# A change to a kernel

A Trainium2 kernel in raw Bass. Each change is traced through the code before it is run; then its result is given, and at the end why.

## The inputs

The reference program's inputs, by name, type and shape:

~~~text
r_dense: float32 [2048, 13]
r_sparse_idx: int32 [2048, 26]
L0_rec_emb_tables: float32 [26, 12500, 64]
L0_rec_dw1: float32 [13, 64]
L0_rec_db1: float32 [64]
L0_rec_dw2: float32 [64, 64]
L0_rec_db2: float32 [64]
L0_rec_ow1: float32 [2079, 512]
L0_rec_ob1: float32 [512]
L0_rec_ow2: float32 [512, 256]
L0_rec_ob2: float32 [256]
L0_rec_ow3: float32 [256, 128]
L0_rec_ob3: float32 [128]
L0_rec_ow4: float32 [128, 1]
L0_rec_ob4: float32 [1]
~~~

## The kernel

This version passes the check below.

~~~python
from contextlib import ExitStack
import numpy as np
import concourse.bass as bass
from concourse import mybir
F32 = mybir.dt.float32
I32 = mybir.dt.int32
U32 = mybir.dt.uint32
U8 = mybir.dt.uint8
ALU = mybir.AluOpType
ACT = mybir.ActivationFunctionType
P = 128
GROUPS = [(0, 4), (4, 8), (8, 12), (12, 13)]
SP_TILES = [2, 4, 5, 7, 8, 10, 12, 13, 15]
ROW_TILES = SP_TILES
SP_ROWS = 32
BATCHES = [(0, 4), (4, 8), (8, 12), (12, 14), (14, 15), (15, 16)]
LAST = BATCHES[-1][0]
LAST_GROUPS = [(0, 4), (4, 8), (8, 10), (10, 12), (12, 13)]
def kernel_body(
    nc: bass.Bass,
    dense_t: bass.AP,
    idx: bass.AP,
    first: bass.AP,
    row_idx: bass.AP,
    table: bass.AP,
    dw1: bass.AP,
    dw2: bass.AP,
    ow1: bass.AP,
    ow1_pairs: bass.AP,
    ow2: bass.AP,
    ow3: bass.AP,
    ow4: bass.AP,
    biases: bass.AP,
    ident: bass.AP,
    out: bass.AP,
    V: int,
):
    ND, B = dense_t.shape
    D = dw1.shape[1]
    H1, H2, H3 = ow1.shape[1], ow2.shape[1], ow3.shape[1]
    TILES = B // P
    ROW_BYTES = 4 * D
    NF = idx.shape[2]
    NP = NF // 2
    SLOTS = NF + 1
    NDELTA = (SLOTS - 1) // 2
    NPAIR = SLOTS * NDELTA
    QUAD = 32
    PC = 3
    PR = ow1_pairs.shape[0] // PC
    M1, M2 = H1 // P, H2 // P
    CHUNK = 512
    RING = 4
    NG = len(GROUPS)
    N = max(b - a for a, b in BATCHES) * P
    SETS = P // QUAD
    HALF = QUAD // 2
    GCOLS = SETS * SLOTS
    assert PR * PC >= NPAIR + 1 and PR <= P and 2 * D == P and H3 == P and H1 == CHUNK and GROUPS[-1][1] == NP
    assert TILES == BATCHES[-1][1] == 16
    with ExitStack() as ctx:
        def sb(name, shape, dt=F32):
            return ctx.enter_context(nc.sbuf_tensor(name, shape, dt))
        def psum(name, shape):
            return ctx.enter_context(nc.psum_tensor(name, shape, F32))
        def sem(name):
            return ctx.enter_context(nc.semaphore(name))
        tr_ps = psum("tr_ps", [P, 2, CHUNK])
        gram_ps = psum("gram_ps", [P, SETS, CHUNK])
        l1_ps = [psum(f"l1_ps{i}", [P, CHUNK]) for i in range(2)]
        first_sb = sb("first_sb", [P, 2, NF], I32)
        idx_raw = sb("idx_raw", [P, TILES, NF], I32)
        wrap = sb("wrap", [P, TILES, NF])
        idx_f = sb("idx_f", [P, TILES, NF])
        rows = sb("rows", [P, TILES, NF], U32)
        row_raw = sb("row_raw", [len(ROW_TILES), P], I32)
        row_wrap = sb("row_wrap", [len(ROW_TILES), P])
        row_f = sb("row_f", [len(ROW_TILES), P])
        row_n = sb("row_n", [len(ROW_TILES), P])
        row_of = sb("row_of", [len(ROW_TILES), P], I32)
        row_pair = sb("row_pair", [P, len(ROW_TILES), 2 * D])
        emb = sb("emb", [P, RING, NP, 2 * D])
        feat = [sb(f"feat{i}", [P, NP, P]) for i in range(2)]
        slots = [sb(f"slots{i}", [P, HALF, SETS, QUAD]) for i in range(2)]
        gram_c = sb("gram_c", [P, QUAD, SLOTS])
        gram_b = [sb(f"gram_b{i}", [P, SLOTS + NDELTA, QUAD]) for i in range(2)]
        pairs_b = [sb(f"pairs_b{i}", [P, PC * PR]) for i in range(2)]
        pairs = [sb(f"pairs{i}", [PR, PC, P]) for i in range(2)]
        dense_sb = sb("dense_sb", [ND, B])
        dense_h = sb("dense_h", [D, B])
        dense_e = sb("dense_e", [D, B])
        dw1_sb = sb("dw1_sb", [ND, D])
        dw2_sb = sb("dw2_sb", [D, D])
        w1_sb = sb("w1_sb", [P, NP, H1])
        w1d_sb = sb("w1d_sb", [D, H1])
        w1p_sb = sb("w1p_sb", [PR, PC, H1])
        w2_sb = sb("w2_sb", [P, M1, H2])
        w3_sb = sb("w3_sb", [P, M2, H3])
        w4_sb = sb("w4_sb", [P, 1])
        bias_sb = sb("bias_sb", [P, 6])
        ident_sb = sb("ident_sb", [P, P])
        h1 = [sb(f"h1_{i}", [P, H1]) for i in range(2)]
        h1t = [sb(f"h1t{i}", [P, M1, N]) for i in range(2)]
        h2 = sb("h2", [P, M2, N])
        h3 = sb("h3", [P, N])
        y = sb("y", [1, B])
        OB2, OB3, DB1, DB2, OB4 = 0, M2, M2 + 1, M2 + 2, M2 + 3
        first_in = sem("first_in")
        idx_in = sem("idx_in")
        dense_w_in = sem("dense_w_in")
        ident_in = sem("ident_in")
        w1_in = [sem(f"w1_in{n}") for n in range(NG)]
        w1x_in = sem("w1x_in")
        w234_in = sem("w234_in")
        gathered = [[sem(f"gathered{r}_{n}") for n in range(NG)] for r in range(RING)]
        row_gathered = [sem(f"row_gathered{i}") for i in range(len(ROW_TILES))]
        row_idx_in = sem("row_idx_in")
        row_step = sem("row_step")
        last_gathered = [sem(f"last_gathered{i}") for i in range(2)]
        out_stored = sem("out_stored")
        idx_step = sem("idx_step")
        rows_in = sem("rows_in")
        consts_in = sem("consts_in")
        dense1_done = sem("dense1_done")
        dense2_done = sem("dense2_done")
        dense_h_ready = sem("dense_h_ready")
        dense_e_ready = sem("dense_e_ready")
        transposed = sem("transposed")
        feat_act = sem("feat_act")
        feat_dve = sem("feat_dve")
        dense_slot = sem("dense_slot")
        slots_act = sem("slots_act")
        slots_dve = sem("slots_dve")
        gram_done = sem("gram_done")
        gram_act = sem("gram_act")
        gram_dve = sem("gram_dve")
        gram_turned = sem("gram_turned")
        gram_ext = sem("gram_ext")
        pairs_picked = sem("pairs_picked")
        pairs_turned = sem("pairs_turned")
        pairs_in = sem("pairs_in")
        l1_done = sem("l1_done")
        h1_ready = sem("h1_ready")
        h1_turned = sem("h1_turned")
        h1t_ready = sem("h1t_ready")
        l2_done = sem("l2_done")
        l3_done = sem("l3_done")
        l4_done = sem("l4_done")
        upper_out = sem("upper_out")
        last_picked = sem("last_picked")
        last_ext = sem("last_ext")
        last_l1 = sem("last_l1")
        last_h1 = sem("last_h1")
        last_l2 = sem("last_l2")
        last_h2 = sem("last_h2")
        last_l3 = sem("last_l3")
        last_h3 = sem("last_h3")
        last_l4 = sem("last_l4")
        last_y = sem("last_y")
        table_bytes = table.bitcast(U8).rearrange("(o v) d -> o (v d)", o=1)
        w1_dram = ow1[D:D + NP * P, :].rearrange("(k p) n -> p k n", p=P)
        def row_numbers(engine, first, count):
            i, p = divmod(first, P)
            return nc.values_load_multi_w_load_instructions(
                row_of[i:i + 1, p:p + count], engines=[engine], min_val=0, max_val=(NF * V - 1) * ROW_BYTES,
                skip_runtime_bounds_check_because="DVE clamps every row number")[1]
        block = ctx.enter_context(nc.Block())
        def end_stage(t):
            if 4 <= t < 12:
                return divmod(t - 4, 4)
            return {12: (2, 0), 13: (2, 2), 14: (3, 2)}.get(t)
        def mid_stages(t):
            return {13: [(2, 1)], 14: [(2, 3), (3, 0), (3, 1)]}.get(t, [])
        def groups(t):
            return LAST_GROUPS if t == LAST else GROUPS
        def out_count(stage):
            return 4 * stage[0] + stage[1] + 1
        def upper_ps(b, s):
            if b == 3 and s < 2:
                return gram_ps[:, 2 + s, :]
            if b == 4:
                return l1_ps[0][:] if s == 1 else gram_ps[:, 3, :]
            return tr_ps[:, 1, :]
        def last_ps(s):
            return l1_ps[0][:] if s == 1 else tr_ps[:, 0 if s == 2 else 1, :]
        def upper_cols(b):
            return (BATCHES[b][1] - BATCHES[b][0]) * P
        @block.sync
        def _(sp):
            sp.dma_start(first_sb[:], first).then_inc(first_in, 16)
            sp.dma_start(ident_sb[:], ident).then_inc(ident_in, 16)
            for n, (a, b) in enumerate(GROUPS):
                sp.dma_start(w1_sb[:, a:b, :], w1_dram[:, a:b, :]).then_inc(w1_in[n], 16)
            sp.dma_start(w1d_sb[:], ow1[0:D, :]).then_inc(w1x_in, 16)
            sp.dma_start(w1p_sb[:], ow1_pairs.rearrange("(c r) n -> r c n", r=PR)).then_inc(w1x_in, 16)
            sp.wait_ge(row_step, 4)
            for i in range(len(SP_TILES)):
                for p in range(0, P, SP_ROWS):
                    r = row_numbers(mybir.EngineType.SP, i * P + p, SP_ROWS)
                    for k in range(SP_ROWS):
                        sp.dma_start(row_pair[p + k:p + k + 1, i, D:2 * D].bitcast(U8),
                                     table_bytes[:, bass.ds(r[k], ROW_BYTES)]).then_inc(row_gathered[i], 16)
            for b, (a, e) in enumerate(BATCHES):
                if a == LAST:
                    sp.wait_ge(last_y, 1)
                else:
                    sp.wait_ge(upper_out, 4 * b + 4)
                sp.dma_start(out[a * P:e * P, :].rearrange("b o -> o b"), y[:, a * P:e * P]).then_inc(out_stored, 16)
            sp.wait_ge(out_stored, 16 * len(BATCHES))
        @block.gpsimd
        def _(pool):
            for t in range(TILES):
                pool.wait_ge(rows_in, min(t, 1) + 1)
                if t >= 1:
                    pool.wait_ge(transposed, (t - 1) * NG + 1)
                for n, (a, b) in enumerate(GROUPS):
                    by_row = n == NG - 1 and t in ROW_TILES
                    for c in range(2 * a, 2 * b - by_row):
                        home = row_pair[:, ROW_TILES.index(t)] if by_row else emb[:, t % RING, c // 2]
                        pool.indirect_dma_start(
                            out=home[:, c % 2 * D:(c % 2 + 1) * D], out_offset=None, in_=table,
                            in_offset=bass.IndirectOffsetOnAxis(ap=rows[:, t, c:c + 1], axis=0),
                        ).then_inc(last_gathered[(c // 2 - a) // 2] if t == LAST and n == 2 else gathered[t % RING][n], 16)
        @block.vector
        def _(dve):
            step = 0
            for a, b in ((0, 1), (1, TILES)):
                if a == 0:
                    dve.wait_ge(first_in, 16)
                    r = first_sb[:, 1:2, :]
                else:
                    dve.wait_ge(idx_in, 16)
                    r = idx_raw[:, a:b, :]
                w, f = wrap[:, a:b, :], idx_f[:, a:b, :]
                base = first_sb[:, 0:1, :].to_broadcast([P, b - a, NF])
                nc.vector.tensor_scalar(w, r, 0.0, float(V), ALU.is_lt, ALU.mult).then_inc(idx_step, 1)
                dve.wait_ge(idx_step, step + 1)
                nc.vector.scalar_tensor_tensor(out=f, in0=r, scalar=float(-V), in1=w,
                                               op0=ALU.max, op1=ALU.add).then_inc(idx_step, 1)
                dve.wait_ge(idx_step, step + 2)
                nc.vector.scalar_tensor_tensor(out=rows[:, a:b, :], in0=f, scalar=float(V - 1), in1=base,
                                               op0=ALU.min, op1=ALU.add).then_inc(rows_in, 1)
                step += 2
            dve.wait_ge(row_idx_in, 16)
            nc.vector.tensor_scalar(row_wrap[:], row_raw[:], 0.0, float(V), ALU.is_lt, ALU.mult).then_inc(row_step, 1)
            dve.wait_ge(row_step, 1)
            nc.vector.scalar_tensor_tensor(out=row_f[:], in0=row_raw[:], scalar=float(-V), in1=row_wrap[:],
                                           op0=ALU.max, op1=ALU.add).then_inc(row_step, 1)
            dve.wait_ge(row_step, 2)
            nc.vector.tensor_scalar(row_n[:], row_f[:], float(V - 1), float((NF - 1) * V),
                                    ALU.min, ALU.add).then_inc(row_step, 1)
            dve.wait_ge(row_step, 3)
            nc.vector.tensor_single_scalar(row_of[:], row_n[:], float(ROW_BYTES), ALU.mult).then_inc(row_step, 1)
            for i in range(2):
                nc.vector.memset(slots[i][:, :, :, SLOTS:QUAD], 0.0).then_inc(consts_in, 1)
                nc.vector.memset(pairs_b[i][:, NPAIR:NPAIR + 1], 1.0).then_inc(consts_in, 1)
                nc.vector.memset(pairs_b[i][:, NPAIR + 1:PC * PR], 0.0).then_inc(consts_in, 1)
            dve.wait_ge(dense_w_in, 4 * 16)
            def evac_features(t, n):
                a, b = groups(t)[n]
                src = tr_ps[:, n % 2, 0:(b - a) * P].rearrange("p (k c) -> p k c", c=P)
                dve.wait_ge(transposed, t * NG + n + 1)
                nc.vector.tensor_copy(feat[t % 2][:, a:b, :], src).then_inc(feat_dve, 1)
            def group_slots(t, n):
                a, b = groups(t)[n]
                dve.wait_ge(transposed, t * NG + n + 1)
                for half, base in ((0, a), (1, NP + a)):
                    src = tr_ps[half * D:(half + 1) * D, n % 2, 0:(b - a) * P].rearrange(
                        "p (k c h j) -> p h j c k", k=b - a, h=2, j=HALF)
                    for h in range(2):
                        last = nc.vector.tensor_copy(slots[t % 2][h * D:(h + 1) * D, :, :, base:base + b - a], src[:, h])
                last.then_inc(slots_dve, 1)
            def pairs_copy(t):
                dve.wait_ge(pairs_turned, t + 1)
                nc.vector.tensor_copy(pairs[t % 2][:], tr_ps[0:PR, 0, 0:PC * P].rearrange(
                    "p (c b) -> p c b", b=P)).then_inc(pairs_in, 1)
            def hidden1_turn(t):
                dve.wait_ge(h1_turned, t + 1)
                b = sum(t >= e for _, e in BATCHES)
                c = (t - BATCHES[b][0]) * P
                nc.vector.tensor_copy(h1t[b % 2][:, :, c:c + P],
                                      l1_ps[t % 2][:].rearrange("p (m b) -> p m b", b=P)).then_inc(h1t_ready, 1)
            def gram_copies(t, half):
                dve.wait_ge(gram_done, 2 * t + half + 1)
                if half == 0 and t >= 1:
                    dve.wait_ge(gram_turned, t)
                for q in (2, 3):
                    rows_q = slice(q * QUAD, (q + 1) * QUAD)
                    src = gram_ps[rows_q, :, 0:SETS * GCOLS].rearrange(
                        "p (h k) (r c g) -> p h k r c g", h=2, r=SETS, c=SETS)[:, :, :, :, q, :]
                    dst = gram_c[rows_q].rearrange("p (h w k r) g -> p h w k r g", h=2, w=2, k=2)[:, :, half]
                    last = nc.vector.tensor_copy(dst, src)
                last.then_inc(gram_dve, 1)
            def turn_gram(t):
                dve.wait_ge(gram_act, 2 * t + 2)
                dve.wait_ge(gram_dve, 2 * t + 2)
                if t >= 2:
                    dve.wait_ge(pairs_picked, t - 1)
                nc.vector.transpose(gram_b[t % 2][:, 0:SLOTS, :],
                                    gram_c[:].rearrange("p i g -> p g i")).then_inc(gram_turned, 1)
            def hidden2(b):
                n = upper_cols(b)
                dve.wait_ge(l2_done, 2 * b + 2)
                nc.vector.tensor_scalar(h2[:, 1, 0:n], upper_ps(b, 1)[:, 0:n], bias_sb[:, OB2 + 1:OB2 + 2], 0.0,
                                        ALU.add, ALU.max).then_inc(upper_out, 1)
            def turn_last_gram():
                dve.wait_ge(gram_done, 2 * LAST + 1)
                src = gram_ps[:, 0:2, :].rearrange("p k (j g) -> p g (k j)", g=QUAD)[:, 0:SLOTS, :]
                nc.vector.transpose(gram_b[LAST % 2][:, 0:SLOTS, :], src).then_inc(gram_turned, 1)
            def pick_high_pairs():
                g = gram_b[LAST % 2]
                dve.wait_ge(gram_turned, LAST + 1)
                nc.vector.tensor_copy(g[:, SLOTS:SLOTS + NDELTA, SLOTS - NDELTA:SLOTS],
                                      g[:, 0:NDELTA, SLOTS - NDELTA:SLOTS]).then_inc(last_ext, 1)
                dve.wait_ge(last_ext, 1)
                flat = g[:].rearrange("p g f -> p (g f)")
                n = NDELTA + 1
                src = bass.AP(tensor=flat.tensor, offset=flat.offset + QUAD + n * (QUAD + 1),
                              ap=[flat.ap[0], [QUAD + 1, SLOTS - n], [QUAD, NDELTA]])
                nc.vector.tensor_copy(pairs_b[LAST % 2][:, n * NDELTA:NPAIR].rearrange("p (s d) -> p s d", d=NDELTA),
                                      src).then_inc(last_picked, 1)
            def last_hidden2():
                dve.wait_ge(last_l2, 2)
                nc.vector.tensor_scalar(h2[:, 1, 0:P], last_ps(1)[:, 0:P], bias_sb[:, OB2 + 1:OB2 + 2], 0.0,
                                        ALU.add, ALU.max).then_inc(last_h2, 1)
            for t in range(LAST):
                if t >= 1:
                    gram_copies(t - 1, 0)
                    if end_stage(t - 1) and end_stage(t - 1)[1] == 1:
                        hidden2(end_stage(t - 1)[0])
                    gram_copies(t - 1, 1)
                    turn_gram(t - 1)
                    pairs_copy(t - 1)
                evac_features(t, 1)
                group_slots(t, 1)
                if t >= 1:
                    hidden1_turn(t - 1)
                for b, s in mid_stages(t):
                    if s == 1:
                        hidden2(b)
                evac_features(t, 3)
                group_slots(t, 3)
            gram_copies(14, 0)
            gram_copies(14, 1)
            turn_gram(14)
            pairs_copy(14)
            evac_features(15, 1)
            group_slots(15, 1)
            hidden1_turn(14)
            hidden2(4)
            evac_features(15, 3)
            group_slots(15, 3)
            group_slots(15, 4)
            evac_features(15, 4)
            turn_last_gram()
            pick_high_pairs()
            pairs_copy(15)
            last_hidden2()
        @block.scalar
        def _(act):
            act.dma_start(idx_raw[:], idx).then_inc(idx_in, 16)
            act.dma_start(bias_sb[:], biases).then_inc(dense_w_in, 16)
            act.dma_start(dense_sb[:], dense_t).then_inc(dense_w_in, 16)
            act.dma_start(dw1_sb[:], dw1).then_inc(dense_w_in, 16)
            act.dma_start(dw2_sb[:], dw2).then_inc(dense_w_in, 16)
            act.dma_start(row_raw[:], row_idx).then_inc(row_idx_in, 16)
            act.wait_ge(dense_w_in, 4 * 16)
            for c in range(B // CHUNK):
                cols = slice(c * CHUNK, (c + 1) * CHUNK)
                act.wait_ge(dense1_done, c + 1)
                nc.scalar.activation(dense_h[:, cols], gram_ps[0:D, c, :], ACT.Relu,
                                     bias=bias_sb[0:D, DB1:DB1 + 1]).then_inc(dense_h_ready, 1)
            for c in range(B // CHUNK):
                cols = slice(c * CHUNK, (c + 1) * CHUNK)
                act.wait_ge(dense2_done, c + 1)
                nc.scalar.activation(dense_e[:, cols], gram_ps[0:D, c, :], ACT.Relu,
                                     bias=bias_sb[0:D, DB2:DB2 + 1]).then_inc(dense_e_ready, 1)
            act.wait_ge(dense_e_ready, B // CHUNK)
            def evac_features(t, n):
                a, b = groups(t)[n]
                src = tr_ps[:, n % 2, 0:(b - a) * P].rearrange("p (k c) -> p k c", c=P)
                act.wait_ge(transposed, t * NG + n + 1)
                nc.scalar.copy(feat[t % 2][:, a:b, :], src).then_inc(feat_act, 1)
            def group_slots(t, n):
                a, b = groups(t)[n]
                for half, base in ((0, a), (1, NP + a)):
                    src = tr_ps[half * D:(half + 1) * D, n % 2, 0:(b - a) * P].rearrange(
                        "p (k c h j) -> p h j c k", k=b - a, h=2, j=HALF)
                    for h in range(2):
                        last = nc.scalar.copy(slots[t % 2][h * D:(h + 1) * D, :, :, base:base + b - a], src[:, h])
                last.then_inc(slots_act, 1)
            def gram_copies(t, half):
                act.wait_ge(gram_done, 2 * t + half + 1)
                if half == 0 and t >= 1:
                    act.wait_ge(gram_turned, t)
                for q in (0, 1):
                    rows_q = slice(q * QUAD, (q + 1) * QUAD)
                    src = gram_ps[rows_q, :, 0:SETS * GCOLS].rearrange(
                        "p (h k) (r c g) -> p h k r c g", h=2, r=SETS, c=SETS)[:, :, :, :, q, :]
                    dst = gram_c[rows_q].rearrange("p (h w k r) g -> p h w k r g", h=2, w=2, k=2)[:, :, half]
                    last = nc.scalar.copy(dst, src)
                last.then_inc(gram_act, 1)
            def pick_pairs(t):
                act.wait_ge(gram_turned, t + 1)
                g = gram_b[t % 2]
                nc.scalar.copy(g[:, SLOTS:SLOTS + NDELTA, SLOTS - NDELTA:SLOTS],
                               g[:, 0:NDELTA, SLOTS - NDELTA:SLOTS]).then_inc(gram_ext, 1)
                act.wait_ge(gram_ext, t + 1)
                flat = g[:].rearrange("p g f -> p (g f)")
                src = bass.AP(tensor=flat.tensor, offset=flat.offset + QUAD,
                              ap=[flat.ap[0], [QUAD + 1, SLOTS], [QUAD, NDELTA]])
                nc.scalar.copy(pairs_b[t % 2][:, 0:NPAIR].rearrange("p (s d) -> p s d", d=NDELTA), src).then_inc(
                    pairs_picked, 1)
            def hidden1(t):
                act.wait_ge(l1_done, t + 1)
                nc.scalar.activation(h1[t % 2][:], l1_ps[t % 2][:], ACT.Relu).then_inc(h1_ready, 1)
            def hidden2(b):
                n = upper_cols(b)
                act.wait_ge(l2_done, 2 * b + 1)
                nc.scalar.activation(h2[:, 0, 0:n], upper_ps(b, 0)[:, 0:n], ACT.Relu,
                                     bias=bias_sb[:, OB2:OB2 + 1]).then_inc(upper_out, 1)
            def hidden3(b):
                n = upper_cols(b)
                act.wait_ge(l3_done, b + 1)
                nc.scalar.activation(h3[:, 0:n], upper_ps(b, 2)[:, 0:n], ACT.Relu,
                                     bias=bias_sb[:, OB3:OB3 + 1]).then_inc(upper_out, 1)
            def result(b):
                n, c = upper_cols(b), BATCHES[b][0] * P
                act.wait_ge(l4_done, b + 1)
                nc.scalar.activation(y[0:1, c:c + n], upper_ps(b, 3)[0:1, 0:n], ACT.Identity,
                                     bias=bias_sb[0:1, OB4:OB4 + 1]).then_inc(upper_out, 1)
            def dense_slots(t):
                src = dense_e[:, t * P:(t + 1) * P].rearrange("p (c h j) -> p h j c", h=2, j=HALF)
                for h in range(2):
                    last = nc.scalar.copy(slots[t % 2][h * D:(h + 1) * D, :, :, NF], src[:, h])
                last.then_inc(dense_slot, 1)
            def upper_act(b, s):
                if s == 0:
                    hidden2(b)
                elif s == 2:
                    hidden3(b)
                elif s == 3:
                    result(b)
            def pick_low_pairs():
                act.wait_ge(gram_turned, LAST + 1)
                flat = gram_b[LAST % 2][:].rearrange("p g f -> p (g f)")
                n = NDELTA + 1
                src = bass.AP(tensor=flat.tensor, offset=flat.offset + QUAD,
                              ap=[flat.ap[0], [QUAD + 1, n], [QUAD, NDELTA]])
                nc.scalar.copy(pairs_b[LAST % 2][:, 0:n * NDELTA].rearrange("p (s d) -> p s d", d=NDELTA),
                               src).then_inc(last_picked, 1)
            def last_hidden1(part):
                m = slice(2 * part, 2 * part + 2)
                act.wait_ge(last_l1, part + 1)
                src = (l1_ps[LAST % 2][:, 0:2 * P], gram_ps[:, 2, 0:2 * P])[part].rearrange("p (m b) -> p m b", b=P)
                nc.scalar.activation(h1t[1][:, m, 0:P], src, ACT.Relu).then_inc(last_h1, 1)
            def last_hidden2():
                act.wait_ge(last_l2, 1)
                nc.scalar.activation(h2[:, 0, 0:P], last_ps(0)[:, 0:P], ACT.Relu,
                                     bias=bias_sb[:, OB2:OB2 + 1]).then_inc(last_h2, 1)
            def last_hidden3():
                act.wait_ge(last_l3, 1)
                nc.scalar.activation(h3[:, 0:P], last_ps(2)[:, 0:P], ACT.Relu,
                                     bias=bias_sb[:, OB3:OB3 + 1]).then_inc(last_h3, 1)
            def last_result():
                act.wait_ge(last_l4, 1)
                nc.scalar.activation(y[0:1, LAST * P:B], last_ps(3)[0:1, 0:P], ACT.Identity,
                                     bias=bias_sb[0:1, OB4:OB4 + 1]).then_inc(last_y, 1)
            for t in range(LAST):
                if t >= 1:
                    gram_copies(t - 1, 0)
                    if end_stage(t - 1):
                        upper_act(*end_stage(t - 1))
                    gram_copies(t - 1, 1)
                evac_features(t, 0)
                group_slots(t, 0)
                if t >= 1:
                    pick_pairs(t - 1)
                    hidden1(t - 1)
                dense_slots(t)
                if t == 0:
                    act.dma_start(w2_sb[:], ow2.rearrange("(k p) n -> p k n", p=P)).then_inc(w234_in, 16)
                    act.dma_start(w3_sb[:], ow3.rearrange("(k p) n -> p k n", p=P)).then_inc(w234_in, 16)
                    act.dma_start(w4_sb[:], ow4).then_inc(w234_in, 16)
                for stage in mid_stages(t):
                    upper_act(*stage)
                evac_features(t, 2)
                group_slots(t, 2)
            gram_copies(14, 0)
            hidden3(3)
            gram_copies(14, 1)
            result(3)
            evac_features(15, 0)
            group_slots(15, 0)
            pick_pairs(14)
            hidden1(14)
            dense_slots(15)
            hidden2(4)
            evac_features(15, 2)
            group_slots(15, 2)
            hidden3(4)
            result(4)
            pick_low_pairs()
            last_hidden1(0)
            last_hidden1(1)
            last_hidden2()
            last_hidden3()
            last_result()
        @block.tensor
        def _(pe):
            pe.addr_align(256, offset=34)
            pe.wait_ge(dense_w_in, 4 * 16)
            for c in range(B // CHUNK):
                nc.tensor.matmul(gram_ps[0:D, c, :], dw1_sb[:], dense_sb[:, c * CHUNK:(c + 1) * CHUNK],
                                 start=True, stop=True).then_inc(dense1_done, 1)
            for c in range(B // CHUNK):
                pe.wait_ge(dense_h_ready, c + 1)
                nc.tensor.matmul(gram_ps[0:D, c, :], dw2_sb[:], dense_h[:, c * CHUNK:(c + 1) * CHUNK],
                                 start=True, stop=True).then_inc(dense2_done, 1)
            pe.wait_ge(ident_in, 16)
            pe.wait_ge(consts_in, 6)
            pe.wait_ge(dense_e_ready, B // CHUNK)
            def transposes(t, n):
                a, b = GROUPS[n]
                if 2 * t + n // 2 > 0:
                    pe.wait_ge((slots_act, slots_dve)[n % 2], 2 * t + n // 2)
                if n == 1 and t >= 1 and end_stage(t - 1):
                    pe.wait_ge(upper_out, out_count(end_stage(t - 1)))
                if n == 2 and t >= 1:
                    pe.wait_ge(pairs_in, t)
                if n == 3 and mid_stages(t):
                    pe.wait_ge(upper_out, out_count(mid_stages(t)[0]))
                fewer = [u for u in ROW_TILES if u % RING == t % RING and u <= t and n == NG - 1]
                pe.wait_ge(gathered[t % RING][n], (t // RING + 1) * 32 * (b - a) - 16 * len(fewer))
                if t in fewer:
                    pe.wait_ge(row_gathered[ROW_TILES.index(t)], 16 * P)
                for k in range(a, b):
                    home = row_pair[:, ROW_TILES.index(t), :] if t in fewer else emb[:, t % RING, k, :]
                    last = nc.tensor.transpose(tr_ps[:, n % 2, (k - a) * P:(k - a + 1) * P], home, ident_sb[:])
                last.then_inc(transposed, 1)
            def last_transposes(n):
                a, b = LAST_GROUPS[n]
                if n in (2, 3):
                    pe.wait_ge(last_gathered[n - 2], 32 * (b - a))
                else:
                    pe.wait_ge(gathered[LAST % RING][3], (LAST // RING + 1) * 32 - 16 * len(
                        [u for u in ROW_TILES if u % RING == LAST % RING]))
                    pe.wait_ge(row_gathered[ROW_TILES.index(LAST)], 16 * P)
                for k in range(a, b):
                    home = row_pair[:, ROW_TILES.index(LAST), :] if n == 4 else emb[:, LAST % RING, k, :]
                    last = nc.tensor.transpose(tr_ps[:, n % 2, (k - a) * P:(k - a + 1) * P], home, ident_sb[:])
                last.then_inc(transposed, 1)
            def turn_pairs(t, evacuated):
                pe.wait_ge(slots_act, evacuated)
                if t == LAST:
                    pe.wait_ge(feat_dve, 2 * LAST + 3)
                    pe.wait_ge(last_picked, 2)
                else:
                    pe.wait_ge(pairs_picked, t + 1)
                for c in range(PC):
                    mm = nc.tensor.transpose(tr_ps[0:PR, 0, c * P:(c + 1) * P],
                                             pairs_b[t % 2][:, c * PR:(c + 1) * PR], ident_sb[:])
                mm.then_inc(pairs_turned, 1)
            def gram(t, half):
                if half == 0:
                    pe.wait_ge(dense_slot, t + 1)
                    pe.wait_ge(slots_act, 2 * t + 2)
                    pe.wait_ge(slots_dve, 2 * t + 2)
                    if t == 14:
                        pe.wait_ge(upper_out, out_count((3, 1)))
                if 2 * t + half > 0:
                    pe.wait_ge(gram_act, 2 * t + half)
                    pe.wait_ge(gram_dve, 2 * t + half)
                for j in range(half * HALF // 2, (half + 1) * HALF // 2):
                    for h in range(2):
                        x = slots[t % 2][h * D:(h + 1) * D, j]
                        bank, r = 2 * h + j // SETS % 2, j % SETS
                        mm = nc.tensor.matmul(gram_ps[:, bank, r * GCOLS:(r + 1) * GCOLS],
                                              x.rearrange("p c f -> p (c f)"), x[:, :, 0:SLOTS],
                                              start=True, stop=True)
                mm.then_inc(gram_done, 1)
            def features1(t, a, b):
                for n in range(a, b):
                    if n == 0:
                        if t == 0:
                            pe.wait_ge(w1x_in, 32)
                            for w in w1_in:
                                pe.wait_ge(w, 16)
                        if t >= 2:
                            pe.wait_ge(h1t_ready, t - 1)
                        nc.tensor.matmul(l1_ps[t % 2][:], dense_e[:, t * P:(t + 1) * P], w1d_sb[:],
                                         start=True, stop=False)
                    else:
                        if n in (1, 9):
                            pe.wait_ge(feat_act, 2 * t + 1 + n // 9)
                        if n in (5, 13):
                            pe.wait_ge(feat_dve, 2 * t + 1 + n // 13)
                        nc.tensor.matmul(l1_ps[t % 2][:], feat[t % 2][:, n - 1, :], w1_sb[:, n - 1, :],
                                         start=False, stop=False)
            def pairs1(t):
                pe.wait_ge(pairs_in, t + 1)
                for c in range(PC):
                    mm = nc.tensor.matmul(l1_ps[t % 2][:], pairs[t % 2][:, c, :], w1p_sb[:, c, :],
                                          start=False, stop=c == PC - 1)
                mm.then_inc(l1_done, 1)
            def turn_hidden1(t):
                pe.wait_ge(h1_ready, t + 1)
                for m in range(M1):
                    mm = nc.tensor.transpose(l1_ps[t % 2][:, m * P:(m + 1) * P], h1[t % 2][:, m * P:(m + 1) * P],
                                             ident_sb[:])
                mm.then_inc(h1_turned, 1)
            def upper(b, s, evacuated):
                n = upper_cols(b)
                pe.wait_ge(slots_dve, evacuated)
                if b + s > 0 and (b, s) not in ((3, 1), (4, 1)):
                    pe.wait_ge(upper_out, 4 * b + s)
                if (b, s) == (3, 0):
                    pe.wait_ge(gram_act, 2 * 13 + 2)
                    pe.wait_ge(gram_dve, 2 * 13 + 2)
                if s == 0:
                    pe.wait_ge(h1t_ready, BATCHES[b][1])
                    if b == 0:
                        pe.wait_ge(w234_in, 48)
                if s in (0, 1):
                    for k in range(M1):
                        mm = nc.tensor.matmul(upper_ps(b, s)[:, 0:n], w2_sb[:, k, s * P:(s + 1) * P], h1t[b % 2][:, k, 0:n],
                                              start=(k == 0), stop=(k == M1 - 1))
                    mm.then_inc(l2_done, 1)
                elif s == 2:
                    for k in range(M2):
                        mm = nc.tensor.matmul(upper_ps(b, s)[:, 0:n], w3_sb[:, k, :], h2[:, k, 0:n],
                                              start=(k == 0), stop=(k == M2 - 1))
                    mm.then_inc(l3_done, 1)
                else:
                    nc.tensor.matmul(upper_ps(b, s)[0:1, 0:n], w4_sb[:], h3[:, 0:n], start=True, stop=True).then_inc(l4_done, 1)
            def last_gram():
                pe.wait_ge(slots_dve, 2 * LAST + 3)
                for j in range(HALF):
                    for c in range(SETS):
                        for h in range(2):
                            x = slots[LAST % 2][h * D:(h + 1) * D, j, c]
                            mm = nc.tensor.matmul(gram_ps[c * QUAD:(c + 1) * QUAD, h, j * QUAD:j * QUAD + SLOTS],
                                                  x, x[:, 0:SLOTS], start=True, stop=True)
                mm.then_inc(gram_done, 1)
            def last_l1_ps(m):
                return (l1_ps[LAST % 2][:], gram_ps[:, 2, :])[m // 2][:, m % 2 * P:(m % 2 + 1) * P]
            def last_features1(a, b):
                for n in range(a, b):
                    if n == 0:
                        pe.wait_ge(h1t_ready, LAST - 1)
                        pe.wait_ge(gram_act, 2 * LAST)
                        pe.wait_ge(gram_dve, 2 * LAST)
                        w, x = w1d_sb[:], dense_e[:, LAST * P:B]
                    else:
                        if n in (1, 9):
                            pe.wait_ge(feat_act, 2 * LAST + 1 + n // 9)
                        if n in (5, 11, 13):
                            pe.wait_ge(feat_dve, 2 * LAST + 1 + n // 11 + n // 13)
                        w, x = w1_sb[:, n - 1, :], feat[LAST % 2][:, n - 1, :]
                    for m in range(M1):
                        nc.tensor.matmul(last_l1_ps(m), w[:, m * P:(m + 1) * P], x,
                                         start=(n == 0 and m % 2 == 0), stop=False)
            def last_pairs1():
                pe.wait_ge(pairs_in, LAST + 1)
                for m in range(M1):
                    for c in range(PC):
                        mm = nc.tensor.matmul(last_l1_ps(m), w1p_sb[:, c, m * P:(m + 1) * P],
                                              pairs[LAST % 2][:, c, :], start=False, stop=c == PC - 1 and m % 2 == 1)
                    if m % 2 == 1:
                        mm.then_inc(last_l1, 1)
            def last_layer2():
                for part in range(2):
                    pe.wait_ge(last_h1, part + 1)
                    for s in range(M2):
                        for k in (2 * part, 2 * part + 1):
                            mm = nc.tensor.matmul(last_ps(s)[:, 0:P], w2_sb[:, k, s * P:(s + 1) * P],
                                                  h1t[1][:, k, 0:P], start=(k == 0), stop=(k == M1 - 1))
                        if part == 1:
                            mm.then_inc(last_l2, 1)
            def last_layer3():
                pe.wait_ge(last_h2, 2)
                for k in range(M2):
                    mm = nc.tensor.matmul(last_ps(2)[:, 0:P], w3_sb[:, k, :], h2[:, k, 0:P],
                                          start=(k == 0), stop=(k == M2 - 1))
                mm.then_inc(last_l3, 1)
            def last_layer4():
                pe.wait_ge(last_h3, 1)
                nc.tensor.matmul(last_ps(3)[0:1, 0:P], w4_sb[:], h3[:, 0:P], start=True, stop=True).then_inc(last_l4, 1)
            for t in range(LAST):
                if t >= 1:
                    gram(t - 1, 1)
                transposes(t, 0)
                features1(t, 0, 5)
                if t >= 1:
                    turn_pairs(t - 1, 2 * t + 1)
                    pairs1(t - 1)
                transposes(t, 1)
                if t >= 1:
                    turn_hidden1(t - 1)
                features1(t, 5, 9)
                for stage in mid_stages(t):
                    upper(*stage, 2 * t + 1)
                transposes(t, 2)
                transposes(t, 3)
                features1(t, 9, 14)
                gram(t, 0)
                if end_stage(t):
                    upper(*end_stage(t), 2 * t + 2)
            gram(14, 1)
            upper(3, 3, 30)
            transposes(15, 0)
            last_features1(0, 5)
            turn_pairs(14, 31)
            pairs1(14)
            pe.wait_ge(upper_out, 16)
            transposes(15, 1)
            turn_hidden1(14)
            last_features1(5, 9)
            upper(4, 0, 31)
            upper(4, 1, 31)
            pe.wait_ge(pairs_in, 15)
            last_transposes(2)
            last_features1(9, 11)
            pe.wait_ge(dense_slot, LAST + 1)
            pe.wait_ge(slots_act, 2 * LAST + 2)
            last_transposes(3)
            upper(4, 2, 31)
            last_transposes(4)
            upper(4, 3, 31)
            last_features1(11, 12)
            last_gram()
            last_features1(12, 14)
            turn_pairs(15, 32)
            last_pairs1()
            last_layer2()
            last_layer3()
            last_layer4()
def pair_rows(slots, deltas, emb_of_slot):
    n = len(emb_of_slot)
    number = {}
    for f in range(n):
        for g in range(f + 1, n):
            number[f, g] = len(number)
    order = []
    for s in range(slots):
        for d in range(1, deltas + 1):
            f, g = emb_of_slot[s], emb_of_slot[(s + d) % slots]
            order.append(number[min(f, g), max(f, g)])
    return order
def kernel(**inputs):
    import numpy as _np
    import concourse.bacc as _bacc
    from concourse import mybir as _mybir
    from concourse.bass_utils import run_bass_kernel_spmd as _run
    x = {k.removeprefix("L0_rec_"): _np.asarray(v) for k, v in inputs.items()}
    NF, V, D = x["emb_tables"].shape
    B = x["r_dense"].shape[0]
    NP, SLOTS = NF // 2, NF + 1
    tiles = B // P
    idx = x["r_sparse_idx"].reshape(tiles, P, NF).transpose(1, 0, 2)
    emb_of_slot = [2 * k + 1 for k in range(NP)] + [2 * k + 2 for k in range(NP)] + [0]
    ow1_pairs = _np.zeros((3 * 118, x["ow1"].shape[1]), _np.float32)
    ow1_pairs[0:351] = x["ow1"][SLOTS * D:][_np.array(pair_rows(SLOTS, NF // 2, emb_of_slot))]
    ow1_pairs[351] = x["ob1"]
    biases = _np.zeros((P, 6), _np.float32)
    biases[:, 0:2] = x["ob2"].reshape(2, P).T
    biases[:, 2] = x["ob3"]
    biases[0:D, 3] = x["db1"]
    biases[0:D, 4] = x["db2"]
    biases[0, 5] = x["ob4"][0]
    base = _np.tile(_np.arange(NF, dtype=_np.int32) * V, (P, 1))
    arrays = {
        "dense_t_dram": x["r_dense"].T,
        "idx_dram": idx,
        "first_dram": _np.stack([base, idx[:, 0]], axis=1),
        "row_idx_dram": _np.stack([idx[:, t, NF - 1] for t in ROW_TILES]),
        "table_dram": x["emb_tables"].reshape(NF * V, D),
        "dw1_dram": x["dw1"],
        "dw2_dram": x["dw2"],
        "ow1_dram": x["ow1"],
        "ow1_pairs_dram": ow1_pairs,
        "ow2_dram": x["ow2"],
        "ow3_dram": x["ow3"],
        "ow4_dram": x["ow4"],
        "biases_dram": biases,
        "ident_dram": _np.eye(P, dtype=_np.float32),
    }
    arrays = {k: _np.ascontiguousarray(v) for k, v in arrays.items()}
    nc = _bacc.Bacc("TRN2", target_bir_lowering=False, num_devices=1)
    args = [nc.dram_tensor(k, a.shape, _mybir.dt.from_np(a.dtype), kind="ExternalInput").ap()
            for k, a in arrays.items()]
    args.append(nc.dram_tensor("out_dram", (B, 1), F32, kind="ExternalOutput").ap())
    kernel_body(nc, *args, V)
    r = _run(nc, [arrays], core_ids=[0])
    return r.results[0]["out_dram"]
~~~

## The check

Each version is built for the chip and then run in the instruction-level simulator with its race detector on. The run must end, and the outputs must be finite and agree with the reference within bounds. A version can fail by a data race, a semaphore race, a deadlock, NaN or inf, wrong values, a read of memory that it has not written, or a refusal by the build. The simulator fills memory that was never written with NaN and refuses most reads of bytes that still belong to an earlier tile. The race detector takes semaphore waits and drains, with what follows from them, as order. Queue order serves between TensorE's matmuls and transposes, except in the row-tile case below; on another engine it does not order a compute instruction's write after an earlier compute instruction's read, whatever the distance. It also counts as data races, when nothing orders them, two engines on one PSUM bank and 32-partition quadrant, reads included; two matmuls from different row tiles of one tiling mode into one bank and quadrant; and two Pool instructions in which different Q7 cores both read or both write the same 16 partitions, the cores being counted from each operand's start partition. A wait on an engine's compute instruction covers its earlier compute instructions. Most reads of SBUF or PSUM bytes last written under another tensor's name are refused, padding included.

## Change 1, to the kernel above

~~~diff
--- before.py
+++ after.py
@@ -15,6 +15,7 @@
 SP_ROWS = 32
 BATCHES = [(0, 4), (4, 8), (8, 12), (12, 14), (14, 15), (15, 16)]
 LAST = BATCHES[-1][0]
+LAST_BY_FOUR = 3
 LAST_GROUPS = [(0, 4), (4, 8), (8, 10), (10, 12), (12, 13)]
 def kernel_body(
     nc: bass.Bass,
@@ -147,7 +148,11 @@
         l3_done = sem("l3_done")
         l4_done = sem("l4_done")
         upper_out = sem("upper_out")
-        last_picked = sem("last_picked")
+        last_four = sem("last_four")
+        last_moved = sem("last_moved")
+        last_low = sem("last_low")
+        last_high = sem("last_high")
+        last_pairs_in = [sem(f"last_pairs_in{c}") for c in range(PC)]
         last_ext = sem("last_ext")
         last_l1 = sem("last_l1")
         last_h1 = sem("last_h1")
@@ -183,6 +188,16 @@
             return tr_ps[:, 1, :]
         def last_ps(s):
             return l1_ps[0][:] if s == 1 else tr_ps[:, 0 if s == 2 else 1, :]
+        def four_ps(k):
+            return (tr_ps[:, 1, :], l1_ps[0][:], gram_ps[:, 3, :])[k]
+        def four_move(k, q):
+            rows_q = slice(q * QUAD, (q + 1) * QUAD)
+            src = four_ps(k)[rows_q, 0:SETS * GCOLS].rearrange("p (j h c g) -> p j h c g", j=2, h=2, c=SETS)[:, :, :, q, :]
+            dst = gram_ps[rows_q, 0:2, 2 * k * QUAD:(2 * k + 2) * QUAD].rearrange(
+                "p h (j g) -> p j h g", g=QUAD)[:, :, :, 0:SLOTS]
+            return dst, src
+        def last_turned(c):
+            return (tr_ps[0:PR, 0, 0:P], tr_ps[0:PR, 1, 0:P], l1_ps[0][0:PR, 0:P])[c]
         def upper_cols(b):
             return (BATCHES[b][1] - BATCHES[b][0]) * P
         @block.sync
@@ -303,8 +318,22 @@
                 dve.wait_ge(l2_done, 2 * b + 2)
                 nc.vector.tensor_scalar(h2[:, 1, 0:n], upper_ps(b, 1)[:, 0:n], bias_sb[:, OB2 + 1:OB2 + 2], 0.0,
                                         ALU.add, ALU.max).then_inc(upper_out, 1)
+            def last_group_slots(n):
+                a, b = groups(LAST)[n]
+                dve.wait_ge(transposed, LAST * NG + n + 1)
+                src = tr_ps[0:D, n % 2, 0:(b - a) * P].rearrange("p (k c h j) -> p h j c k", k=b - a, h=2, j=HALF)
+                for h in range(2):
+                    last = nc.vector.tensor_copy(slots[LAST % 2][h * D:(h + 1) * D, :, :, a:b], src[:, h])
+                last.then_inc(slots_dve, 1)
+            def move_fours():
+                for k in range(LAST_BY_FOUR):
+                    dve.wait_ge(last_four, k + 1)
+                    for q in (2, 3):
+                        last = nc.vector.tensor_copy(*four_move(k, q))
+                    last.then_inc(last_moved, 1)
             def turn_last_gram():
                 dve.wait_ge(gram_done, 2 * LAST + 1)
+                dve.wait_ge(last_moved, 2 * LAST_BY_FOUR)
                 src = gram_ps[:, 0:2, :].rearrange("p k (j g) -> p g (k j)", g=QUAD)[:, 0:SLOTS, :]
                 nc.vector.transpose(gram_b[LAST % 2][:, 0:SLOTS, :], src).then_inc(gram_turned, 1)
             def pick_high_pairs():
@@ -318,7 +347,10 @@
                 src = bass.AP(tensor=flat.tensor, offset=flat.offset + QUAD + n * (QUAD + 1),
                               ap=[flat.ap[0], [QUAD + 1, SLOTS - n], [QUAD, NDELTA]])
                 nc.vector.tensor_copy(pairs_b[LAST % 2][:, n * NDELTA:NPAIR].rearrange("p (s d) -> p s d", d=NDELTA),
-                                      src).then_inc(last_picked, 1)
+                                      src).then_inc(last_high, 1)
+            def last_pairs_copy(c):
+                dve.wait_ge(pairs_turned, LAST + 1 + c)
+                nc.vector.tensor_copy(pairs[LAST % 2][:, c, :], last_turned(c)).then_inc(last_pairs_in[c], 1)
             def last_hidden2():
                 dve.wait_ge(last_l2, 2)
                 nc.vector.tensor_scalar(h2[:, 1, 0:P], last_ps(1)[:, 0:P], bias_sb[:, OB2 + 1:OB2 + 2], 0.0,
@@ -349,12 +381,14 @@
             hidden1_turn(14)
             hidden2(4)
             evac_features(15, 3)
-            group_slots(15, 3)
-            group_slots(15, 4)
+            last_group_slots(3)
+            last_group_slots(4)
             evac_features(15, 4)
+            move_fours()
             turn_last_gram()
             pick_high_pairs()
-            pairs_copy(15)
+            last_pairs_copy(0)
+            last_pairs_copy(2)
             last_hidden2()
         @block.scalar
         def _(act):
@@ -441,6 +475,19 @@
                     hidden3(b)
                 elif s == 3:
                     result(b)
+            def last_group_slots(n):
+                a, b = groups(LAST)[n]
+                act.wait_ge(transposed, LAST * NG + n + 1)
+                src = tr_ps[D:2 * D, n % 2, 0:(b - a) * P].rearrange("p (k c h j) -> p h j c k", k=b - a, h=2, j=HALF)
+                for h in range(2):
+                    last = nc.scalar.copy(slots[LAST % 2][h * D:(h + 1) * D, :, :, NP + a:NP + b], src[:, h])
+                last.then_inc(slots_act, 1)
+            def move_fours():
+                for k in range(LAST_BY_FOUR):
+                    act.wait_ge(last_four, k + 1)
+                    for q in (0, 1):
+                        last = nc.scalar.copy(*four_move(k, q))
+                    last.then_inc(last_moved, 1)
             def pick_low_pairs():
                 act.wait_ge(gram_turned, LAST + 1)
                 flat = gram_b[LAST % 2][:].rearrange("p g f -> p (g f)")
@@ -448,7 +495,10 @@
                 src = bass.AP(tensor=flat.tensor, offset=flat.offset + QUAD,
                               ap=[flat.ap[0], [QUAD + 1, n], [QUAD, NDELTA]])
                 nc.scalar.copy(pairs_b[LAST % 2][:, 0:n * NDELTA].rearrange("p (s d) -> p s d", d=NDELTA),
-                               src).then_inc(last_picked, 1)
+                               src).then_inc(last_low, 1)
+            def last_pairs_copy(c):
+                act.wait_ge(pairs_turned, LAST + 1 + c)
+                nc.scalar.copy(pairs[LAST % 2][:, c, :], last_turned(c)).then_inc(last_pairs_in[c], 1)
             def last_hidden1(part):
                 m = slice(2 * part, 2 * part + 2)
                 act.wait_ge(last_l1, part + 1)
@@ -498,11 +548,15 @@
             hidden2(4)
             evac_features(15, 2)
             group_slots(15, 2)
+            last_group_slots(3)
             hidden3(4)
-            result(4)
+            last_group_slots(4)
+            move_fours()
             pick_low_pairs()
+            last_pairs_copy(1)
             last_hidden1(0)
             last_hidden1(1)
+            result(4)
             last_hidden2()
             last_hidden3()
             last_result()
@@ -552,11 +606,7 @@
                 last.then_inc(transposed, 1)
             def turn_pairs(t, evacuated):
                 pe.wait_ge(slots_act, evacuated)
-                if t == LAST:
-                    pe.wait_ge(feat_dve, 2 * LAST + 3)
-                    pe.wait_ge(last_picked, 2)
-                else:
-                    pe.wait_ge(pairs_picked, t + 1)
+                pe.wait_ge(pairs_picked, t + 1)
                 for c in range(PC):
                     mm = nc.tensor.transpose(tr_ps[0:PR, 0, c * P:(c + 1) * P],
                                              pairs_b[t % 2][:, c * PR:(c + 1) * PR], ident_sb[:])
@@ -634,14 +684,36 @@
                 else:
                     nc.tensor.matmul(upper_ps(b, s)[0:1, 0:n], w4_sb[:], h3[:, 0:n], start=True, stop=True).then_inc(l4_done, 1)
             def last_gram():
+                pe.wait_ge(slots_act, 2 * LAST + 4)
                 pe.wait_ge(slots_dve, 2 * LAST + 3)
-                for j in range(HALF):
+                for k in range(LAST_BY_FOUR):
+                    if k == 0:
+                        pe.wait_ge(feat_dve, 2 * LAST + 2)
+                    if k == 2:
+                        pe.wait_ge(upper_out, 19)
+                    for j in range(2):
+                        for h in range(2):
+                            x = slots[LAST % 2][h * D:(h + 1) * D, 2 * k + j]
+                            r = 2 * j + h
+                            mm = nc.tensor.matmul(four_ps(k)[:, r * GCOLS:(r + 1) * GCOLS],
+                                                  x.rearrange("p c f -> p (c f)"), x[:, :, 0:SLOTS],
+                                                  start=True, stop=True)
+                    mm.then_inc(last_four, 1)
+                for j in range(2 * LAST_BY_FOUR, HALF):
                     for c in range(SETS):
                         for h in range(2):
                             x = slots[LAST % 2][h * D:(h + 1) * D, j, c]
                             mm = nc.tensor.matmul(gram_ps[c * QUAD:(c + 1) * QUAD, h, j * QUAD:j * QUAD + SLOTS],
                                                   x, x[:, 0:SLOTS], start=True, stop=True)
                 mm.then_inc(gram_done, 1)
+            def turn_last_pairs():
+                pe.wait_ge(feat_dve, 2 * LAST + 3)
+                pe.wait_ge(last_low, 1)
+                for c in range(PC):
+                    if c == 1:
+                        pe.wait_ge(last_high, 1)
+                    nc.tensor.transpose(last_turned(c), pairs_b[LAST % 2][:, c * PR:(c + 1) * PR],
+                                        ident_sb[:]).then_inc(pairs_turned, 1)
             def last_l1_ps(m):
                 return (l1_ps[LAST % 2][:], gram_ps[:, 2, :])[m // 2][:, m % 2 * P:(m % 2 + 1) * P]
             def last_features1(a, b):
@@ -661,13 +733,13 @@
                         nc.tensor.matmul(last_l1_ps(m), w[:, m * P:(m + 1) * P], x,
                                          start=(n == 0 and m % 2 == 0), stop=False)
             def last_pairs1():
-                pe.wait_ge(pairs_in, LAST + 1)
-                for m in range(M1):
-                    for c in range(PC):
+                for c in range(PC):
+                    pe.wait_ge(last_pairs_in[c], 1)
+                    for m in range(M1):
                         mm = nc.tensor.matmul(last_l1_ps(m), w1p_sb[:, c, m * P:(m + 1) * P],
                                               pairs[LAST % 2][:, c, :], start=False, stop=c == PC - 1 and m % 2 == 1)
-                    if m % 2 == 1:
-                        mm.then_inc(last_l1, 1)
+                        if c == PC - 1 and m % 2 == 1:
+                            mm.then_inc(last_l1, 1)
             def last_layer2():
                 for part in range(2):
                     pe.wait_ge(last_h1, part + 1)
@@ -726,12 +798,12 @@
             last_transposes(3)
             upper(4, 2, 31)
             last_transposes(4)
-            upper(4, 3, 31)
             last_features1(11, 12)
             last_gram()
             last_features1(12, 14)
-            turn_pairs(15, 32)
+            turn_last_pairs()
             last_pairs1()
+            upper(4, 3, 31)
             last_layer2()
             last_layer3()
             last_layer4()
~~~

### Trace

1. Hunks in order.
- `LAST_BY_FOUR = 3`.
- `last_picked` gives way to `last_four`, `last_moved`, `last_low`, `last_high`, `last_pairs_in[0..2]`.
- `four_ps` (tr_ps bank 1, l1_ps[0], gram_ps bank 3), `four_move` (into gram_ps banks 0:2), `last_turned` (tr_ps banks 0 and 1, l1_ps[0]).
- DVE: `last_group_slots` copies only tr_ps partitions 0:64; `move_fours` for q 2, 3; `turn_last_gram` waits on `last_moved`.
- DVE: `last_high`, `last_pairs_copy`.
- DVE tail: the new calls put in, the order kept.
- ACT: `last_group_slots` on partitions 64:128; `move_fours` for q 0, 1.
- ACT: `last_low`, `last_pairs_copy`.
- ACT tail: `result(4)` moved later.
- PE: `turn_pairs` loses the LAST branch.
- PE: `last_gram` gains three groups of four matmuls; `turn_last_pairs` added.
- PE: `last_pairs1` loops swapped.
- PE tail: `upper(4, 3, 31)` moved after `last_pairs1`.

2. Numbers. NP=13, SLOTS=27, D=64, GCOLS=108, HALF=16, PR=118. `transposed` is 61 after (15,0), 62 after (15,1), 63, 64, 65 after `last_transposes` 2, 3, 4. `slots_act` is 30 after t=14, 31 and 32 after `group_slots(15,0)` and `(15,2)`, 33 and 34 after the new copies. `slots_dve` is 31 after (15,1), then 32, 33. `feat_dve` is 31, 32, 33 after (15,1), (15,3), (15,4). The waits of `last_gram` (34, 33) are the final counts.

3. Group 3, tr_ps bank 1. `last_transposes(3)` writes it and raises `transposed` to 64. DVE runs `evac_features(15, 3)`, which reads `tr_ps[:, 1, 0:256]` on all 128 partitions after `transposed >= 64`. ACT runs the new `last_group_slots(3)`, which reads `tr_ps[D:2 * D, 1, 0:256]` (quadrants 2 and 3) after the same `transposed >= 64`. Does anything order the two reads?
- ACT's order is `group_slots(15, 2)`, then `last_group_slots(3)`, whose only wait is `transposed`. No `feat_dve` wait exists anywhere on ACT.
- The count 64 is raised by PE before the DVE copy can start, so it cannot carry that copy's completion.
- DVE's `evac_features(15, 3)` waits only on `transposed`; before it stand `hidden1_turn(14)` and `hidden2(4)`, both waiting on earlier PE work. A `slots_act >= 33` wait exists nowhere on DVE.
- In the old code DVE alone read bank 1 for this group, with `group_slots(15, 3)` taking both halves.

The Trainium skill, "PSUM — Partial Sum Buffer", states that two engines on one bank and quadrant collide even when both only read, and the check counts this as a data race. Both reads are released by the same increment. The access is unordered on quadrants 2 and 3 of tr_ps bank 1.

4. Group 4, tr_ps bank 0. After `transposed >= 65`, ACT's `last_group_slots(4)` reads partitions 64:128. DVE's `last_group_slots(4)` reads 0:64, a different pair of quadrants, which is allowed. DVE's next instruction `evac_features(15, 4)` reads all 128 partitions of bank 0 with only the `transposed` wait. Nothing puts it after ACT's copy: a second race of the same kind. The PE write itself is safe against ACT's earlier reads of bank 0 through `pe.wait_ge(slots_act, 2 * LAST + 2)`.

5. The `slots[1]` writes. DVE writes f columns 10:12 and 12; ACT writes 23:25 and 25. With the earlier groups (0:10, 13:23), `dense_slots` (26) and the memset (27:32), every column is written. The two engines touch disjoint elements, and `last_gram` waits on both counts.

6. Four-matmul writes against earlier readers.
- k=0, tr_ps bank 1: readers `evac_features(15,3)` (`feat_dve >= 32`), DVE copy (`slots_dve >= 33`), ACT copy (`slots_act >= 34`). All waited.
- k=1, l1_ps[0]: last reader is DVE `hidden2(4)`, and `hidden1_turn(14)` before it; both precede the `slots_dve` 33 increment on DVE.
- k=2, gram_ps bank 3: reader `hidden3(4)` makes `upper_out` 19 (16 after `result(3)`, then 17 and 18 from the two `hidden2(4)`). It also precedes ACT's `slots_act` 34 increment.

7. Row tiles in those matmuls. `x = slots[...][h * D:(h + 1) * D, 2 * k + j]` has K=64, starting at partition 0 for h=0 and 64 for h=1. The output is `four_ps(k)[:, r * GCOLS:(r + 1) * GCOLS]`, r = 2j+h, M=128. For k=0: r=0 (h=0) columns 0:108, r=1 (h=1) columns 108:216, r=2, r=3 up to 432, all in one bank on all four quadrants, with no wait between. In `gram`, `bank = 2 * h + ...` keeps the two h apart, and the remaining `last_gram` loop uses bank h. The new loop does not. The same skill page states that different row tiles may not write one bank at the same time, and the check counts it as a race. This occurs for each k, later than step 3.

8. `four_move`. The source is "(j h c g)" with 2·2·4·27 = 432 columns, matching r and c; shape [32,2,2,27]. The destination is columns 64k..64k+64 of banks 0:2, "(j g)" with g=32 cut to 27; same shape, fp32 into PSUM, one PSUM input, legal for both engines. ACT uses quadrants 0, 1 and DVE 2, 3, so those two do not collide. But the moves start at `last_four >= k + 1`, while PE continues with j = 6..15 into `gram_ps[c*32:(c+1)*32, h, ...]`, banks 0 and 1, every quadrant. No wait on `gram_done` precedes the moves, and PE does not wait on `last_moved`. Columns are disjoint (0:192 against 192:512), the bank and quadrant are shared: a further race.

9. `last_moved >= 6` is the full count from two engines, three each, so it is unambiguous. `turn_last_gram` reads g 0:27 of all 16 j in both banks; j 0..5 come from the moves, 6..15 from PE.

10. `turn_last_pairs`. `pairs_turned` is 15 after t=14, then 16, 17, 18; the waits `LAST + 1 + c` match. c=0 reads `pairs_b` columns 0:118, inside the low part 0:182. c=1 (118:236) and c=2 wait on `last_high`. The bank writes follow the moves through `last_low` ← `gram_turned` ← `last_moved`. Three banks, one reader each.

11. `last_pairs1` gives `last_l1` 1 at (c=2, m=1), on l1_ps[1], and 2 at m=3, on gram_ps bank 2; the readers match. `upper(4, 3, 31)` writes bank 3 after the moves by the same chain, and reads `h3` after `upper_out >= 19`. `last_layer3` rewrites nothing before `result(4)`; `last_hidden3` writes `h3` after `last_l3`, later on PE than that matmul.

12. Deadlock. ACT's `last_group_slots(3)` needs 64, which needs `slots_act` 32, already given. `upper(4, 2)` needs 18. `hidden3(4)` follows, then 65. `result(4)` needs `l4_done` 5, issued after `last_pairs1`, which of ACT's work needs only earlier work. No cycle.

13. Weighing. No build refusal or deadlock shows in the printed lines. Four PSUM conflicts lack any ordering on every schedule. The first met is step 3, ACT's `last_group_slots(3)` against DVE's `evac_features(15, 3)` on tr_ps bank 1; steps 4, 7 and 8 follow and are of the same class. The forecast is a data race.

Verdict before the run: it fails with a data race (chance of passing: 2 in 100).

### Result

The version failed with a data race.

~~~text
PsumBankConflict: PSUM bank conflict (core 0): Activation READ(tr_ps) and the earlier DVE READ(tr_ps) both use PSUM bank 1, partitions 64-95, and nothing orders them: the earlier instruction is DVE instruction #282 and engine Activation is only synchronized with DVE instructions through #280.
Prior Instruction I-5299 : DVE TensorCopy wait:S[transposed]>=64 out=[dt.float32@feat1_set+1280:[[1664, 128], [1, 256]]] in=[dt.float32@tr_ps_set+512:[[1024, 128], [1, 256]]]  update:S[feat_dve]++1
Current Instruction I-5804 : ACT TensorCopy wait:S[transposed]>=64 out=[dt.float32@slots1_set+23:[[2048, 64], [32, 64], [1, 2]]] in=[dt.float32@tr_ps_set+66048:[[1024, 64], [1, 16], [32, 4], [128, 2]]] 
~~~

## Trying a fix

Step 3 found this: DVE #282 is `evac_features(15, 3)`, the Activation read is `last_group_slots(3)`, in tr_ps bank 1, partitions 64-95. `slots_act` waits must order that copy and step 4's. Step 7 needs a PE wait between row tiles; step 8, all direct matmuls before the moves.

~~~diff
--- before.py
+++ after.py
@@ -328,5 +328,5 @@
             def move_fours():
                 for k in range(LAST_BY_FOUR):
-                    dve.wait_ge(last_four, k + 1)
+                    dve.wait_ge(last_four, k + 2)
                     for q in (2, 3):
                         last = nc.vector.tensor_copy(*four_move(k, q))
@@ -381,7 +381,9 @@
             hidden1_turn(14)
             hidden2(4)
+            last_group_slots(3)
+            dve.wait_ge(slots_act, 2 * LAST + 3)
             evac_features(15, 3)
-            last_group_slots(3)
             last_group_slots(4)
+            dve.wait_ge(slots_act, 2 * LAST + 4)
             evac_features(15, 4)
             move_fours()
@@ -485,5 +487,5 @@
             def move_fours():
                 for k in range(LAST_BY_FOUR):
-                    act.wait_ge(last_four, k + 1)
+                    act.wait_ge(last_four, k + 2)
                     for q in (0, 1):
                         last = nc.scalar.copy(*four_move(k, q))
@@ -687,4 +689,12 @@
                 pe.wait_ge(slots_act, 2 * LAST + 4)
                 pe.wait_ge(slots_dve, 2 * LAST + 3)
+                def four_half(k, h):
+                    for j in range(2):
+                        x = slots[LAST % 2][h * D:(h + 1) * D, 2 * k + j]
+                        r = 2 * j + h
+                        mm = nc.tensor.matmul(four_ps(k)[:, r * GCOLS:(r + 1) * GCOLS],
+                                              x.rearrange("p c f -> p (c f)"), x[:, :, 0:SLOTS],
+                                              start=True, stop=True)
+                    return mm
                 for k in range(LAST_BY_FOUR):
                     if k == 0:
@@ -692,12 +702,6 @@
                     if k == 2:
                         pe.wait_ge(upper_out, 19)
-                    for j in range(2):
-                        for h in range(2):
-                            x = slots[LAST % 2][h * D:(h + 1) * D, 2 * k + j]
-                            r = 2 * j + h
-                            mm = nc.tensor.matmul(four_ps(k)[:, r * GCOLS:(r + 1) * GCOLS],
-                                                  x.rearrange("p c f -> p (c f)"), x[:, :, 0:SLOTS],
-                                                  start=True, stop=True)
-                    mm.then_inc(last_four, 1)
+                    mm = four_half(k, 0)
+                mm.then_inc(last_four, 1)
                 for j in range(2 * LAST_BY_FOUR, HALF):
                     for c in range(SETS):
@@ -707,4 +711,7 @@
                                                   x, x[:, 0:SLOTS], start=True, stop=True)
                 mm.then_inc(gram_done, 1)
+                pe.wait_ge(last_four, 1)
+                for k in range(LAST_BY_FOUR):
+                    four_half(k, 1).then_inc(last_four, 1)
             def turn_last_pairs():
                 pe.wait_ge(feat_dve, 2 * LAST + 3)
~~~

DVE reads the lower half beside ACT's copy, then evacuates all quadrants after `slots_act` 33 or 34. PE waits for `last_four` 1 before the second row tile; the moves wait for 2, 3 and 4, which cover the direct matmuls. The ACT copies need no later DVE work, so the new waits close no cycle. The risk left is a hidden conflict in the tail, whose `last_moved` and `last_turned` chains appear complete; a pass is likelier than not. Chance of passing: 84 in 100.

The patched version passed the check.

The pass shows that the patched waits leave no reported race, deadlock or wrong value; it was not run on a chip. It is a cure: both engines still split the slot copies and all three four-matmul groups remain. Given up are `evac_features(15, 3)` and `evac_features(15, 4)` beside ACT's copies, moves beside direct matmuls, and the two row tiles of each four-matmul group with no wait between them. The mends for steps 4, 7 and 8 were not tested singly. The PE wait on `upper_out` 19 is redundant behind `slots_act` 34.

## Why change 1 failed

The Trainium skill, "PSUM — Partial Sum Buffer", decides it: two engines may not use one bank and quadrant at once, reads included, so a shared producer's count protects neither reader. Before the change DVE's queue held both reads of that bank. By that page a chip is harmed when the two reads overlap: `PSUM_COLLISION`, status 1004, and mostly wrong data.

The trace in hindsight. Step 3 decided it: it named both instructions, the bank and the shared wait, as the message does. The failing run settles step 3 as the conflict reported first, as step 13 forecast. The conflicts of steps 4, 7 and 8 were never reported by a run; they hold on the printed code, and the patched version orders each. Its pass bears out step 8's reading that the `four_move` operands are legal, and step 12's finding of no cycle survives the added waits.

To carry over. When a PSUM evacuation is split between ScalarE and VectorE by partition range, list every reader of that bank, the unchanged full-height copies included. Any two accesses of that bank on different engines that share a quadrant, reads and writes alike, need an order between them, by a wait of one on the other, direct or through a chain of waits; a shared wait on the producer does not order them.
